# A change to a kernel

A Trainium2 kernel in raw Bass. Each change is traced through the code before it is run; then its result is given, and at the end why.

## The inputs

From the reference program:

~~~python
kernel_name = 'mk_decoder_preln_d1_seqx_r8_916a0b'
~~~

The reference program's inputs, by name, type and shape:

~~~text
x: float32 [4, 256, 256]
ctx_512: float32 [4, 256, 64]
L0_attn_W_in: float32 [4640, 256]
L0_attn_conv_w: float32 [4352, 4]
L0_attn_conv_b: float32 [4352]
L0_attn_D: float32 [32]
L0_attn_z_bias: float32 [256]
L0_attn_W_out: float32 [256, 256]
L0_xattn_W: float32 [1, 128]
L0_xattn_b: float32 [1]
L0_ffn_Wr: float32 [256, 7]
L0_ffn_br: float32 [7]
L0_ffn_gate_bias: float32 [7]
L0_ffn_Wup: float32 [7, 256, 256]
L0_ffn_bup: float32 [7, 256]
L0_ffn_Wgate: float32 [7, 256, 256]
L0_ffn_bgate: float32 [7, 256]
L0_ffn_Wdown: float32 [7, 256, 256]
L0_ffn_bdown: float32 [7, 256]
L0_ffn_Wsu: float32 [256, 256]
L0_ffn_bsu: float32 [256]
L0_ffn_Wsg: float32 [256, 256]
L0_ffn_bsg: float32 [256]
L0_ffn_Wsd: float32 [256, 256]
L0_ffn_bsd: float32 [256]
~~~

## The kernel

This version passes the check below. Parts that the changes do not touch are left out, as marked.

~~~python
from contextlib import ExitStack
import concourse.bass as bass
from concourse import mybir
P = 128
F32 = mybir.dt.float32
F32R = mybir.dt.float32r
BF16 = mybir.dt.bfloat16
ALU = mybir.AluOpType
ACT = mybir.ActivationFunctionType
AX = mybir.AxisListType
NSEQ, SEQ, DM = 4, 256, 256
T = NSEQ * SEQ // P
HALF = 512
KD = DM // P
NH, HD, NS = 32, 8, 64
PAIRS = NH // 2
TAPS = 4
C_X, C_B = 0, DM
C_C = C_B + NH * NS
C_Z = C_C + NH * NS
C_A = C_Z + DM
ZA = DM + NH
NE = 8
# ... lines 24 to 31 left out
BIAS_ROWS = 2 * 32 + NE
EARLY = 2 * HD * (PAIRS // 2 - 2)
def decoder_layer(nc, x, ctx_in, W_in, conv_w, conv_b, D, z_bias, W_out, xw, xb, Wr, br, gate_bias,
# ... lines 35 to 41 left out
    with ExitStack() as stack:
        def sb(name, shape, dt=F32):
            return stack.enter_context(nc.sbuf_tensor(name, shape, dt))
        def sem(name):
            return stack.enter_context(nc.semaphore(name))
        bank = [stack.enter_context(nc.psum_tensor(f"bank{i}", [P, HALF], F32)) for i in range(8)]
        ident = sb("ident", [P, P])
        tab = sb("tab", [ROWS, 2, P])
        carry = sb("carry", [P, 2 * P])
        earlier = sb("earlier", [P, NR, NR])
        xres = sb("xres", [P, T, DM])
# ... lines 53 to 59 left out
        uth = sb("uth", [P, KD, T * P], F32R)
        utl = sb("utl", [P, KD, T * P], F32R)
        xtok = sb("xtok", [P, T, DM])
        xsd = sb("xsd", [P, NSEQ, DM])
        xn = sb("xn", [P, T, DM])
# ... lines 65 to 67 left out
        sig = sb("sig", [P, T, DM])
# ... lines 69 to 76 left out
        w_raw = [sb(f"w_raw{i}", [P, 2, DM]) for i in range(2)]
        parts = sb("parts", [P, 4, HALF], F32R)
        wth = [parts[:, i, :].rearrange("p (a k c) -> p a k c", a=2, k=KD) for i in range(2)]
        wtl = [parts[:, 2 + i, :].rearrange("p (a k c) -> p a k c", a=2, k=KD) for i in range(2)]
        conv = [sb(f"conv{i}", [P, 2, T * P]) for i in range(2)]
# ... lines 82 to 84 left out
        with ExitStack() as scan:
            cr = [[scan.enter_context(nc.sbuf_tensor(f"cr{i}_{a}", [ROWS, 2, T, P], BF16)) for a in range(2)]
                  for i in range(2)]
            dec = [scan.enter_context(nc.sbuf_tensor(f"dec{i}", [P, HALF], F32)) for i in range(2)]
            g = [scan.enter_context(nc.sbuf_tensor(f"g{i}", [P, HALF], F32)) for i in range(2)]
        uh = sb("uh", [P, 4, HALF], F32R)
        ul = sb("ul", [P, 4, HALF], F32R)
        el = sb("el", [P, 4, HALF], F32R)
# ... lines 93 to 101 left out
        wsp = sb("wsp", [P, 2, DM])
        wzh = sb("wzh", [P, KD, DM], F32R)
        wzl = sb("wzl", [P, KD, DM], F32R)
# ... lines 105 to 107 left out
        woT = sb("woT", [P, KD, DM])
# ... lines 109 to 112 left out
        ew_raw = [sb(f"ew_raw{i}", [P, 3, KD * DM]) for i in range(2)]
        ewh = [sb(f"ewh{i}", [P, 3, KD, DM], F32R) for i in range(2)]
        ewl = [sb(f"ewl{i}", [P, 3, KD, DM], F32R) for i in range(2)]
        eh = parts
        b_rows = sb("b_rows", [2 * NE, DM])
        b_cols = sb("b_cols", [P, NE, 2, KD])
        eb = [sb(f"eb{i}", [P, 2, KD]) for i in range(2)]
        bd3 = sb("bd3", [BIAS_ROWS, DM], F32R)
        wr_raw = sb("wr_raw", [P, KD, 8])
        wrh = sb("wrh", [P, KD, 8], F32R)
# ... lines 123 to 128 left out
        prob = sb("prob", [P, T, NE])
        lgT = zT[0:NE, 0, :]
        late = xtok[:].rearrange("p t d -> p (t d)")
        gt = late[:, 0:T * NR * NR].rearrange("p (t a b) -> p t a b", t=T, a=NR)
        ge = late[:, HALF:HALF + T * NR * NR].rearrange("p (t a b) -> p t a b", t=T, a=NR)
        prob3 = late[:, 2 * HALF:2 * HALF + T * BIAS_ROWS].bitcast(F32R).rearrange("p (t r) -> p t r", t=T)
        biasT = [w[0:BIAS_ROWS, :, :].rearrange("r k d -> r (k d)") for w in (wzh, wzl)]
        bd_raw = soft[0:BIAS_ROWS, :]
        u32 = conv[0][:].rearrange("p a (b n) -> p (a b) n", n=HALF)
        e32 = conv[1][:].rearrange("p a (b n) -> p (a b) n", n=HALF)
        wz_rawz = ew_raw[0][:, 0, :].rearrange("p (a d) -> p a d", a=2)
        wz_rawa = ew_raw[0][0:NH, 1, 0:DM]
# ... lines 141 to 151 left out
        def z_part(v):
            return zT[:, v // 2, HALF * (v % 2):HALF * (v % 2 + 1)]
# ... lines 154 to 164 left out
        zsp_in, ce_half, late_gated = sem("zsp_in"), sem("ce_half"), [sem(f"late_gated{i}") for i in range(2)]
# ... lines 166 to 169 left out
        norm_done, xn_done, xn2_done = sem("norm_done"), sem("xn_done"), sem("xn2_done")
# ... lines 171 to 180 left out
        proj_done, acc_first, tap_done = sem("proj_done"), sem("acc_first"), sem("tap_done")
        expo_done, exp_done, cb_done = sem("expo_done"), sem("exp_done"), sem("cb_done")
        g_done, y_done = sem("g_done"), sem("y_done")
        b_turned, b_read, st_done, st_read = sem("b_turned"), sem("b_read"), sem("st_done"), sem("st_read")
        stT_done, stT_read = sem("stT_done"), sem("stT_read")
        inter_done, ce_done, y_read = sem("inter_done"), sem("ce_done"), sem("y_read")
# ... lines 187 to 190 left out
        lg_done, lgT_read = sem("lg_done"), sem("lgT_read")
        yz_done = sem("yz_done")
        o_done, o_read = sem("o_done"), sem("o_read")
# ... lines 194 to 202 left out
        def at_least(eng, s, n):
            if not isinstance(n, int) or n > 0:
                eng.wait_ge(s, n)
# ... lines 206 to 214 left out
        def over_experts(eng, body):
            for e in range(2):
                body(e, e // 2, e % 2)
            with eng.Fori(1, NE // 2 - 1) as k:
                body(2 * k, k, 0)
                body(2 * k + 1, k, 1)
# ... lines 221 to 231 stand in the diff
        @block.sync
        def _(sp):
            def rows(w, m):
                if isinstance(m, int) and m == 0:
                    return w[C_X:C_B].rearrange("(j r) ... -> r j ...", j=2)
                return w[C_B:C_Z].rearrange("(j r) ... -> r j ...", j=2)[bass.ds(P * (m - 1), P)]
            def load_w(m, q):
                at_least(sp, w_turned, m - 1)
                sp.dma_start(w_raw[q][:], rows(W_in, m)).then_inc(w_in[q], 16)
            def load_taps(m, q):
                at_least(sp, tap_done, 12 * (m - 1))
# ... lines 243 to 245 left out
            def load_cum(m, q):
                at_least(sp, expo_done, 4 * (m - 2))
# ... lines 248 to 255 left out
            def load_ecx(m, q):
                at_least(sp, ce_done, m - 2)
# ... lines 258 to 267 left out
            for i in range(2):
                sp.dma_start(xres[:, 4 * i:4 * i + 4, :], x_v[:, 4 * i:4 * i + 4, :]).then_inc(x_in[i], 16)
            load_w(0, 0)
            sp.dma_start(wz_rawz, W_in[C_Z:C_Z + DM, :].rearrange("(a p) d -> p a d", p=P)).then_inc(wz_in, 16)
# ... lines 272 to 285 left out
            for dst, src in ((b_rows[0:NR, :], bup), (b_rows[NR:NE, :], bsu.unsqueeze(0)),
                             (b_rows[NE:NE + NR, :], bgate), (b_rows[NE + NR:2 * NE, :], bsg.unsqueeze(0))):
# ... lines 288 to 305 left out
            for r in range(0, BIAS_ROWS, 32):
                sp.dma_start(bd_raw[r:r + NR, :], bdown).then_inc(small_in, 16)
                sp.dma_start(bd_raw[r + NR:r + NE, :], bsd.unsqueeze(0)).then_inc(small_in, 16)
# ... lines 309 to 311 left out
            def load_expert(e, q):
                at_least(sp, ewl_done, 3 * (e - 1))
                for j, w in enumerate((Wup, Wgate, Wdown)):
                    sp.dma_start(ew_raw[q][:, j, :].rearrange("p (k d) -> p k d", k=KD),
                                 w[bass.ds(e, 1), :, :].rearrange("e (k p) d -> p (e k) d", p=P)).then_inc(ew_in[q], 16)
            def load_late(p):
                r = slice(EARLY + 2 * HD * p, EARLY + 2 * HD * (p + 1))
                for i in range(4):
                    rows_i = slice(32 * i, 32 * i + 2 * HD)
                    for a, src in enumerate((zT, yD)):
                        sp.dma_start(zsp[rows_i, p, a, :].rearrange("p (h t) -> p h t", h=2),
                                     src[r, 1, :].rearrange("p (h i t) -> p i h t", h=2, i=4)[:, i]).then_inc(zsp_in, 16)
                    sp.dma_start(wsp[rows_i, p, :], woT[r, 1, :]).then_inc(zsp_in, 16)
            for n in range(1, PAIRS + 1):
# ... lines 326 to 336 left out
                if n == PAIRS - 2:
                    load_expert(1, 1)
                if n < PAIRS:
                    load_cum(n + 1, 1 - q)
                if n == PAIRS - 1:
                    sp.wait_ge(z_gated, 4)
# ... lines 343 to 348 stand in the diff
                if n < PAIRS:
                    load_ecx(n + 1, 1 - q)
                if n + 3 <= PAIRS:
# ... lines 352 to 359 stand in the diff
            load_expert(6, 0)
            at_least(sp, ewl_done, 3 * (NE - 2))
            for j, w in enumerate((Wsu, Wsg, Wsd)):
                sp.dma_start(ew_raw[1][:, j, :].rearrange("p (k d) -> p k d", k=KD),
                             w.rearrange("(k p) d -> p k d", p=P)).then_inc(ew_in[1], 16)
            for i in range(4):
                sp.wait_ge(acc_done, T * (NE - 1) + 2 * i + 2)
                sp.dma_start(out_v[:, 2 * i:2 * i + 2, :], xres[:, 2 * i:2 * i + 2, :]).then_inc(y_out, 16)
            sp.wait_ge(y_out, 64)
        @block.gpsimd
        def _(pool):
# ... lines 371 to 375 left out
            link(pool.memset(ident[:], 0.0))
            pool.affine_select(out=ident[:], in_=ident[:], compare_op=ALU.not_equal, fill=1.0,
# ... lines 378 to 394 left out
            pool.wait_ge(xn_done, 4)
# ... lines 396 to 430 left out
            for u in range(4):
                c, h = u // 2, slice(HALF * (u % 2), HALF * (u % 2 + 1))
                pool.wait_ge(tap_done, 3 * (u + 1))
                ins = pool.tensor_scalar(yD[:, c, h], conv[0][:, c, h], dcol[:, c:c + 1], None, ALU.mult)
# ... lines 435 to 451 left out
            def decay_c(n, k, q):
                pool.wait_ge(ecx_in[q], 32 * (k + q))
                pool.wait_ge(tap_done, 12 * n + 12)
                at_least(pool, inter_done, n - 1)
                odd = conv[q][:, 1, :].rearrange("p (b c t) -> p b c t", b=NSEQ, c=2)[:, :, 1, :]
                pool.tensor_tensor(ce[:], odd, ecx[q][:], ALU.mult).then_inc(ce_done, 1)
            def gate_y(k, half):
                for q in range(2):
                    pool.wait_ge(yev_out[q], 64 * (PAIRS // 4 if k == 0 else PAIRS // 2 - 1))
                r, c = slice(0, P if k == 0 else EARLY), slice(HALF * half, HALF * (half + 1))
                link(pool.tensor_tensor(yi[r, k, c], yi[r, k, c], yD[r, k, c], ALU.add))
                pool.tensor_tensor(yi[r, k, c], yi[r, k, c], zT[r, k, c], ALU.mult).then_inc(yz_done, 1)
            def gate_late():
                pool.wait_ge(y_read, PAIRS - 1)
# ... lines 466 to 468 left out
            def decay_c_half(n, q, h):
# ... lines 470 to 472 left out
                pool.wait_ge(tap_done, 12 * n + 9 + 3 * h)
                b = slice(2 * h, 2 * h + 2)
                odd = conv[q][:, 1, :].rearrange("p (b c t) -> p b c t", b=NSEQ, c=2)[:, b, 1, :]
# ... lines 476 to 480 left out
            def body(n, k, q):
# ... lines 482 to 485 left out
                for u in range(4):
# ... lines 487 to 507 left out
                    if u == 1 and not end:
                        decay_c(n, k, q)
                        if not last(n, 1):
                            at_least(pool, y_done, 4 * (n - 1))
# ... lines 512 to 516 left out
            def expert(e, k, q):
# ... lines 518 to 525 left out
                for v in ((0, 2) if isinstance(e, int) and e == NE - 1 else range(4)):
# ... lines 527 to 529 left out
                if isinstance(e, int) and e == 1:
                    pool.wait_ge(prob_done, 1)
                    pool.tensor_copy(prob3[:, :, 2 * 32:2 * 32 + NE], prob[:])
                    link(pool.tensor_copy(prob3[:, :, 0:NE], prob[:]))
                    pool.tensor_tensor(prob3[:, :, 32:32 + NE], prob[:], f32(prob3[:, :, 0:NE]),
# ... lines 535 to 537 left out
        def _(act):
# ... lines 539 to 543 left out
            def split_turned(i, b):
                h, k = i % 4 // 2, i % 2
                act.wait_ge(ut_turned, i + 1)
                act.copy(uth[:, k, HALF * h:HALF * (h + 1)], bank[b][:]).then_inc(uth_done, 1)
            def split_w(m, q):
                act.wait_ge(w_turned, m + 1)
                at_least(act, proj_done, 4 * (m - 1))
                act.copy(parts[:, q, :], bank[6][:]).then_inc(wth_done, 1)
            def first_tap(m, k, q, u):
                act.wait_ge(proj_done, 4 * m + u + 1)
                if u == 0:
                    act.wait_ge(taps_in[q], 48 * (k + 1))
                j, h = u // 2, u % 2
                act.activation(conv[q][:, j, HALF * h:HALF * (h + 1)], bank[u % 2][:], ACT.Identity,
                               bias=tap_b[q][:, j:j + 1], scale=taps[q][:, j, TAPS - 1:TAPS]).then_inc(acc_first, 1)
            def root(s, i):
# ... lines 560 to 566 stand in the diff
            def evacuate_z(v):
                act.wait_ge(z_done, v + 1)
                act.activation(z_part(v), bank[2 + v][:], ACT.Identity, bias=zbc[:, v // 2:v // 2 + 1]).then_inc(z_read, 1)
            def evacuate_x(i):
                act.wait_ge(x_turned, i + 1)
                act.copy(xtok[:, 2 * i:2 * i + 2, :].rearrange("p t d -> p (t d)"), bank[2 + i % 2][:]).then_inc(x_read, 1)
            act.preload_act_table(ACT.Sqrt)
            act.wait_ge(const_done, 2)
            act.copy(cr[1][0][STEPS:ROWS, :, :, :], rows_wide()).then_inc(cr1_done, 1)
            act.copy(cr[1][0][0:STEPS, :, :, :], steps_wide(0)).then_inc(cr1_done, 1)
            split_w(0, 0)
            for k in range(KD):
                act.wait_ge(wz_turned, k + 1)
                act.copy(wa[:, k, :], bank[4 + k][:, DM:ZA])
                act.copy(wzh[:, k, :], bank[4 + k][:, 0:DM]).then_inc(wzh_done, 1)
            root(slice(0, T), 1)
            normalise(4, range(4, 8), 1)
            act.preload_act_table_set("natural_log_exp_and_others")
            for i in range(4):
                split_turned(i, i)
# ... lines 587 to 608 left out
            act.copy(b_cols[:].rearrange("p e a k -> p k a e"),
                     bank[6][:, 0:KD * 2 * NE].rearrange("p (k a e) -> p k a e", k=KD, a=2)).then_inc(misc_read, 1)
# ... lines 611 to 614 left out
            act.copy(sdec[:].rearrange("p b h -> p (b h)"), bank[7][:, 0:P]).then_inc(cexp_done, 1)
# ... lines 616 to 618 left out
            act.copy(woT[:].rearrange("p k d -> p (k d)"), bank[7][:]).then_inc(misc_read, 1)
# ... lines 620 to 639 left out
            def evacuate_y(n, k, q):
                act.wait_ge(y_done, 4 * n)
                at_least(act, yev_out[q], 64 * (k + q - 1))
                act.copy(yev[q][:], bank[7][:, 0:2 * P]).then_inc(y_read, 1)
            def decays(n, u):
                a, b = 4 * (n - 1) + u, u % 2
                act.wait_ge(expo_done, a + 1)
                at_least(act, g_done, a - 1)
                act.activation(dec[b][:], bank[4 + b][:], ACT.Exp).then_inc(exp_done, 1)
            def copy_b(n):
                act.wait_ge(b_turned, n)
                at_least(act, stT_done, n - 1)
                act.copy(btok[:].rearrange("p b k -> p (b k)"), bank[6][:]).then_inc(b_read, 1)
            def copy_state_turned(n):
                act.wait_ge(stT_done, n)
                at_least(act, st_done, n - 1)
                act.copy(stT[:], bank[6][:, 0:P]).then_inc(stT_read, 1)
            def copy_state(n):
                act.wait_ge(st_done, n)
                at_least(act, inter_done, n - 1)
                s_v = bank[6][:, P:2 * P].rearrange("p (b r) -> p b r", b=NSEQ)[:, :, 0:2 * HD].rearrange("p b (j d) -> p b j d", j=2)
                for j in range(2):
                    r = slice(NS * j, NS * (j + 1))
                    act.copy(state[r, :, j, :], s_v[r, :, j, :]).then_inc(st_read, 1)
            def split_weights(e, q, j):
                act.copy(ewh[q][:, j, :, :].rearrange("p k d -> p (k d)"), ew_raw[q][:, j, :]).then_inc(ewh_done, 1)
# ... lines 666 to 676 left out
            def body(n, k, q):
# ... lines 678 to 681 left out
                first = isinstance(n, int) and n == 1
                decays(n, 0)
                decays(n, 1)
                if not first:
                    evacuate_y(n - 1, k + q - 1, r)
                copy_b(n)
                if first:
# ... lines 689 to 696 left out
                copy_state_turned(n)
                beside(n, m, km, r, 2)
                copy_state(n)
                if not last(n, 2):
                    split_w(n + 2, q)
                beside(n, m, km, r, 3)
            def last_pair(n):
                decays(n, 0)
# ... lines 705 to 725 stand in the diff
                    for i in range(2):
                        act.wait_ge(prob_turned, i + 1)
# ... lines 728 to 736 stand in the diff
                        act.preload_act_table(ACT.Silu)
                    act.wait_ge(up_done, 4 * e + v + 1)
                    at_least(act, e_done, 4 * (e - 1) + v + 1)
                    act.activation(u32[:, v, :], up_bank(e, v)[:], ACT.Identity,
                                   bias=eb[q][:, 0, v % 2:v % 2 + 1]).then_inc(up_read, 1)
                    if first:
                        act.wait_ge(up_read, v + 1)
                        act.copy(uh[:, v, :], u32[:, v, :]).then_inc(uh_done, 1)
                if first:
                    copy_logits(1)
                elif not (isinstance(e, int) and e == NE - 1):
                    at_least(act, down_done, 4 * e)
# ... lines 749 to 751 left out
                def round_e(v):
                    act.wait_ge(e_done, 4 * e + v + 1)
                    at_least(act, down_done, 4 * e)
                    act.copy(eh[:, v, :], e32[:, v, :]).then_inc(eh_done, 1)
                for v in range(4):
                    act.wait_ge(gate2_done, 4 * e + v + 1)
                    at_least(act, el_done, 4 * (e - 1) + v + 1)
# ... lines 759 to 763 left out
                if first:
# ... lines 765 to 768 left out
        def _(dve):
# ... lines 770 to 774 left out
            def moments(first, tiles, tile, done=None):
                for i, t in enumerate(tiles):
                    ins = dve.bn_stats(stats[:, first + i, :], tile(t))
                link(ins)
                for i in range(len(tiles)):
                    ins = dve.bn_aggr(mv[:, first + i, :], stats[:, first + i, :])
# ... lines 781 to 784 left out
            def means_by_roots(s):
                dve.scalar_tensor_tensor(out=nt1[:, s], in0=mv[:, s, 0], scalar=-1.0, in1=rstd[:, s],
                                         op0=ALU.mult, op1=ALU.mult).then_inc(norm_done, 1)
# ... lines 788 to 802 left out
            def normalise(first, tiles):
                for i, t in enumerate(tiles):
                    c = first + i
                    dve.tensor_scalar(xn[:, t, :], xres[:, t, :], mv[:, c, 0:1], rstd[:, c:c + 1],
                                      ALU.subtract, ALU.mult).then_inc(xn_done, 1)
            def rest_turned(i, b):
                h, k = i % 4 // 2, i % 2
                s = slice(HALF * h, HALF * (h + 1))
                dve.wait_ge(uth_done, i + 1)
                dve.tensor_tensor(utl[:, k, s], bank[b][:], f32(uth[:, k, s]), ALU.subtract).then_inc(utl_done, 1)
# ... lines 813 to 816 left out
            def other_taps(m, q, u, ds=range(1, TAPS)):
                j, h = u // 2, u % 2
                src = bank[u % 2][:].rearrange("p (b l) -> p b l", b=2)
                dst = conv[q][:, j, HALF * h:HALF * (h + 1)].rearrange("p (b l) -> p b l", b=2)
                if ds[0] == 1:
                    dve.wait_ge(acc_first, 4 * m + u + 1)
                for d in ds:
                    if d > 1:
                        dve.wait_ge(tap_done, 3 * (4 * m + u) + d - 1)
                    dve.scalar_tensor_tensor(
                        out=dst[:, :, d:SEQ], in0=src[:, :, 0:SEQ - d], scalar=taps[q][:, j, TAPS - 1 - d:TAPS - d],
                        in1=dst[:, :, d:SEQ], op0=ALU.mult, op1=ALU.add).then_inc(tap_done, 1)
            def from_x(t):
                dve.wait_ge(x_in[t // 4], 16)
                return xres[:, t, :]
# ... lines 832 to 834 left out
            normalise(0, range(4))
            rest_w(0, 0)
            for k in range(KD):
                dve.wait_ge(wzh_done, k + 1)
                dve.tensor_tensor(wzl[:, k, :], bank[4 + k][:, 0:DM], f32(wzh[:, k, :]), ALU.subtract).then_inc(wzl_done, 1)
            for i in range(4):
                rest_turned(i, i)
# ... lines 842 to 860 left out
            def gate_last(h):
                dve.wait_ge(y_done, 4 * (PAIRS - 1) + 2 * (h + 1))
                if h == 0:
                    dve.wait_ge(yev_out[0], 64 * (PAIRS // 2 - 1))
                    dve.wait_ge(zsp_in, 24 * 16)
                c = slice(P * h, P * (h + 1))
                dve.tensor_tensor(yev[0][:, c], y_bank(PAIRS, h)[:, c], zsp[:, 1, 1, c], ALU.add).then_inc(y_read, 1)
                dve.wait_ge(y_read, PAIRS + h)
                dve.tensor_tensor(yev[0][:, c], yev[0][:, c], zsp[:, 1, 0, c], ALU.mult).then_inc(late_gated[1], 1)
            def split_router():
# ... lines 871 to 874 left out
                dve.memset(f32(wrh[:]), 0.0)
                link(dve.memset(f32(wrl[:]), 0.0))
                link(dve.tensor_copy(wrh[:, :, 0:NR], wr_raw[:, :, 0:NR]))
                dve.tensor_tensor(wrl[:, :, 0:NR], wr_raw[:, :, 0:NR], f32(wrh[:, :, 0:NR]),
# ... lines 879 to 883 left out
            def body(n, k, q):
                for u in range(4):
                    a, b = 4 * (n - 1) + u, u % 2
                    if u % 2 == 0:
                        if u == 0:
                            other_taps(n, q, 3)
                        elif not last(n, 1):
                            other_taps(n + 1, 1 - q, 1)
# ... lines 892 to 912 stand in the diff
                return xres[:, t, :]
            def second_block(tiles):
                s = slice(tiles[0], tiles[-1] + 1)
                link(dve.tensor_scalar(nt0[:, s], rstd[:, s], 1 - P_SEM, 1.0, ALU.mult, ALU.add))
                for t in tiles:
                    dve.scalar_tensor_tensor(out=xres[:, t, :], in0=from_projection(t), scalar=nt0[:, t:t + 1],
                                             in1=sig[:, t, :], op0=ALU.mult, op1=ALU.add).then_inc(o_read, 1)
            def shifts(tiles):
                s = slice(tiles[0], tiles[-1] + 1)
                dve.scalar_tensor_tensor(out=shift[:, s], in0=mv[:, s, 0], scalar=P_SEM - 1, in1=rstd[:, s],
                                         op0=ALU.mult, op1=ALU.mult)
            dve.wait_ge(sig_scaled, 1)
            moments(0, range(4), from_projection, mv_done)
            inverse_roots(slice(0, 4), 2, lambda: gate_last(1), False)
            second_block(range(4))
# ... lines 928 to 942 stand in the diff
            def compare():
                dve.wait_ge(gate_done, 1)
                dve.wait_ge(const_done, 3)
                dve.tensor_tensor(lg[:], bank[6][:, 0:T * 8].rearrange("p (t e) -> p t e", t=T)[:, :, 0:NR],
                                  brb[:, 0:1, :].to_broadcast([P, T, NR]), ALU.add).then_inc(lg_read, 1)
                dve.wait_ge(lg_read, 1)
# ... lines 949 to 969 left out
            def accumulate_last():
                for t in range(T):
                    dve.wait_ge(down_done, 4 * (NE - 1) + t // 2 + 1)
                    dve.scalar_tensor_tensor(out=xres[:, t, :], in0=bank[4 + t // 2][:, DM * (t % 2):DM * (t % 2 + 1)],
                                             scalar=shift[:, t:t + 1], in1=xres[:, t, :],
                                             op0=ALU.add, op1=ALU.add).then_inc(acc_done, 1)
            def accumulate(e):
                for t in range(T):
                    dve.wait_ge(down_done, 4 * e + t // 2 + 1)
                    dve.scalar_tensor_tensor(out=xres[:, t, :], in0=bank[4 + t // 2][:, DM * (t % 2):DM * (t % 2 + 1)],
                                             scalar=prob[:, t, bass.ds(e, 1)], in1=xres[:, t, :],
                                             op0=ALU.mult, op1=ALU.add).then_inc(acc_done, 1)
            def expert(e, k, q):
                first, second, final = (isinstance(e, int) and e == i for i in (0, 1, NE - 1))
                for v in range(4 * (not first)):
                    dve.wait_ge(up_read, 4 * e + v + 1)
                    at_least(dve, gate2_done, 4 * e)
                    dve.tensor_copy(uh[:, v, :], u32[:, v, :]).then_inc(uh_done, 1)
                if not first:
                    accumulate(e - 1)
                if not (first or final):
# ... lines 991 to 994 left out
                for v in range(4):
                    if first and v == 2:
# ... lines 997 to 1003 left out
                if first:
# ... lines 1005 to 1007 left out
            dve.wait_ge(acc_done, T * (NE - 1))
            accumulate_last()
        @block.tensor
        def _(pe):
            def high_first(dst, highs, lows, before):
                for i, (left, right) in enumerate(highs):
                    before(i)
                    pe.matmul(dst, left, right, start=(i == 0), stop=False)
                for i, (left, right) in enumerate(lows):
# ... lines 1017 to 1019 left out
            def three(dst, passes, n, begun=False, ends=True):
                for k in range(n):
                    for i, (left, right) in enumerate(passes(k)):
                        ins = pe.matmul(dst, left, right, start=(k == 0 and i == 0 and not begun), stop=(ends and k == n - 1 and i == 2))
                return ins
            def turn_w(m, k, q, waits):
                pe.wait_ge(w_in[q], 16 * (k + 1))
                waits()
                for j in range(2):
                    for d in range(KD):
                        c = (2 * j + d) * P
                        ins = pe.transpose(bank[6][:, c:c + P], w_raw[q][:, j, d * P:(d + 1) * P], ident[:])
                ins.then_inc(w_turned, 1)
            def project_pass(m, q, u, i):
                j, h, k = u // 2, u % 2, i // 3
                if i == 0:
# ... lines 1036 to 1039 left out
                    at_least(pe, tap_done, 3 * (4 * m + u - 1))
                w = (wth, wth, wtl)[i % 3][q][:, j, k, :]
                x_t = (uth, utl, uth)[i % 3][:, k, HALF * h:HALF * (h + 1)]
                ins = pe.matmul(bank[u % 2][:], w, x_t, start=(i == 0), stop=(i == 3 * KD - 1))
                if i == 3 * KD - 1:
                    ins.then_inc(proj_done, 1)
            def project(m, q, u):
                for i in range(3 * KD):
                    project_pass(m, q, u, i)
            def turn_tokens(i, b):
                h, k = i % 4 // 2, i % 2
# ... lines 1051 to 1058 stand in the diff
            def keep_warm(b, operand, count):
                for _ in range(count):
                    pe.matmul(bank[b][:, 0:operand.shape[1]], operand[:, 0:P], operand, start=True, stop=True)
            pe.wait_ge(const_done, 1)
            turn_w(0, 0, 0, lambda: None)
            pe.wait_ge(wz_in, 32)
            for k in range(KD):
                for j in range(2):
                    pe.transpose(bank[4 + k][:, j * P:(j + 1) * P], wz_rawz[:, j, k * P:(k + 1) * P], ident[:])
                pe.transpose(bank[4 + k][:, DM:ZA], wz_rawa[:, k * P:(k + 1) * P], ident[0:NH, 0:NH]).then_inc(wz_turned, 1)
            keep_warm(7, ident[:], 6)
            for i in range(4):
                turn_tokens(i, i)
            turn_w(1, 0, 1, lambda: pe.wait_ge(wtl_done, 1))
            def project_z(v):
                c, h = slice(P * (v // 2), P * (v // 2 + 1)), slice(HALF * (v % 2), HALF * (v % 2 + 1))
                three(bank[2 + v][:], lambda k: [(wzh[:, k, c], uth[:, k, h]), (wzh[:, k, c], utl[:, k, h]),
                                                 (wzl[:, k, c], uth[:, k, h])], KD).then_inc(z_done, 1)
            def project_a():
                pe.wait_ge(wzl_done, KD)
                pe.wait_ge(utl_done, 4)
                for k in range(KD):
                    for i, u in enumerate((uth, utl)):
# ... lines 1082 to 1086 left out
            def turn_x(i):
                pe.wait_ge(tap_done, 9 + 3 * (i // 2))
                at_least(pe, x_read, i - 1)
                for t in range(2):
                    for c in range(2):
                        col = (2 * t + c) * P
                        ins = pe.transpose(bank[2 + i % 2][:, col:col + P],
                                           conv[0][:, c, (2 * i + t) * P:(2 * i + t + 1) * P], ident[:])
# ... lines 1095 to 1111 left out
            for k in range(KD):
                ins = pe.transpose(bank[6][:, k * 2 * NE:(k + 1) * 2 * NE], b_rows[:, k * P:(k + 1) * P], ident[0:2 * NE, 0:2 * NE])
# ... lines 1114 to 1118 left out
            pe.transpose(bank[7][:, 0:P], sdecT[:], ident[:]).then_inc(sdec_turned, 1)
# ... lines 1120 to 1124 left out
            for k in range(KD):
                for j in range(2):
                    c = (2 * k + j) * P
                    ins = pe.transpose(bank[7][:, c:c + P], wo_raw[:, j, k * P:(k + 1) * P], ident[:])
            ins.then_inc(misc_turned, 1)
            pe.wait_ge(z_read, 4)
            def weigh(n, q, u):
                a, h, j = 4 * (n - 1) + u, u // 2, u % 2
                pe.wait_ge(g_done, a + 1)
                if u == 0:
                    pe.wait_ge(xp_done, n)
                    at_least(pe, y_read, n - 1)
                    if isinstance(n, int) and n == 1:
                        pe.wait_ge(misc_read, 2)
                first = u == 0 or (isinstance(n, int) and n == PAIRS and u == 2)
                final = u == 3 or (isinstance(n, int) and n == PAIRS and u == 1)
                for i in range(4):
                    ins = pe.matmul(y_bank(n, h)[32 * i:32 * i + 2 * HD, P * h:P * (h + 1)], xp[q][:, 4 * h + i, j, :],
                                    g[j][:, i * P:(i + 1) * P], start=first, stop=final)
                ins.then_inc(y_done, 1)
            def new_state(n, q):
                pe.wait_ge(b_read, n)
                pe.wait_ge(xp_done, n)
                for b in range(NSEQ):
                    ins = pe.matmul(bank[6][32 * b:32 * (b + 1), 0:P], xs[q][:, b, :], btok[:, b, :], start=True, stop=True)
                ins.then_inc(stT_done, 1)
            def turn_state(n):
                pe.wait_ge(stT_read, n)
                pe.transpose(bank[6][:, P:2 * P], stT[:], ident[:]).then_inc(st_done, 1)
            def from_state(n, h):
# ... lines 1155 to 1158 left out
                elif h == 0:
                    pe.wait_ge(ce_done, n)
                for b in (2 * h, 2 * h + 1):
                    p0 = 32 * (2 * (b % 2) + 1)
                    ins = pe.matmul(y_bank(n, h)[p0:p0 + 2 * HD, P * h:P * (h + 1)],
                                    state[:, b, :, :].rearrange("p j d -> p (j d)"), ce[:, b, :], start=False, stop=False)
# ... lines 1165 to 1179 stand in the diff
                pe.matmul(o_tile(t), yi[r, k, t * P:(t + 1) * P], woT[r, k, :], start=False, stop=False)
            def late_onto_o(p, t):
                pe.wait_ge(late_gated[p], 1 if p == 0 else t // 4 + 1)
                if p == 0:
# ... lines 1184 to 1190 stand in the diff
                h, j = u // 2, u % 2
                if u == 0:
                    pe.wait_ge(cum_in[q], 80 * (k + q))
                at_least(pe, exp_done, 4 * (n - 1) + u - 1)
                for a in range(2):
                    ins = pe.matmul(bank[4 + j][NS * a:NS * (a + 1), :], cl[q][:, j, NS * a:NS * (a + 1)],
                                    cr[q][a][:, j, 4 * h:4 * h + 4, :].rearrange("p t k -> p (t k)"), start=True, stop=True)
# ... lines 1198 to 1209 stand in the diff
                pe.wait_ge(wtl_done, min(n + 2, PAIRS + 1) if isinstance(n, int) else n + 2)
                for i in range(NSEQ):
                    ins = pe.transpose(bank[6][:, i * P:(i + 1) * P], conv[q][:, 0, 2 * i * P:(2 * i + 1) * P], ident[:])
                ins.then_inc(b_turned, 1)
            def passes(m, q, u, span):
                for i in span:
                    project_pass(m, q, u, i)
            def body(n, k, q):
# ... lines 1218 to 1224 left out
                if not (isinstance(n, int) and n == 1):
                    weigh(n - 1, r, 3)
# ... lines 1227 to 1229 left out
                weigh(n, q, 0)
# ... lines 1231 to 1234 left out
                weigh(n, q, 1)
                new_state(n, q)
                passes(m, r, 2, range(6))
                turn_state(n)
                passes(m, r, 3, range(4))
                weigh(n, q, 2)
                pe.wait_ge(st_read, 2 * n)
                if not last(n, 2):
                    turn_w(n + 2, k + 1, q, lambda: None)
                from_state(n, 0)
# ... lines 1245 to 1288 stand in the diff
                for v in tiles:
                    n, m = v // 2, v % 2
                    s = slice(HALF * n, HALF * (n + 1))
                    c = slice(P * m, P * (m + 1))
                    at_least(pe, silu2_done, 4 * (e - 1) + v + 1)
                    def before(i):
                        if isinstance(e, int) and e == 0 and m == 0:
                            if i in (0, 2):
                                pe.wait_ge(uth_done, 5 + 2 * n + i // 2)
                            elif i >= 4:
                                pe.wait_ge(utl_done, 5 + 2 * n + i - 4)
                    high_first(up_bank(e, v)[:], [(w[q][:, 0, k, c], uth[:, k, s]) for k in range(KD) for w in (ewh, ewl)],
                               [(ewh[q][:, 0, k, c], utl[:, k, s]) for k in range(KD)], before).then_inc(up_done, 1)
            def gate(e, q, tiles=range(4)):
                pe.wait_ge(ewl_done, 3 * e + 2)
                for v in tiles:
                    n, m = v // 2, v % 2
                    c = slice(P * m, P * (m + 1))
                    pe.wait_ge(up_read, 4 * e + v + 1)
                    def before(i):
                        if m == 0 and i in (0, 2):
                            pe.wait_ge(uh_done, 4 * e + 2 * n + i // 2 + 1)
                        elif m == 0 and i >= 4:
                            pe.wait_ge(ul_done, 4 * e + 2 * n + i - 3)
                    high_first(up_bank(e, v)[:], [(w[q][:, 1, k, c], uh[:, 2 * n + k, :]) for k in range(KD) for w in (ewh, ewl)],
                               [(ewh[q][:, 1, k, c], ul[:, 2 * n + k, :]) for k in range(KD)], before).then_inc(gate2_done, 1)
            def down(e, q):
                pe.wait_ge(ewl_done, 3 * e + 3)
                end = isinstance(e, int) and e == NE - 1
                for t in range(T * end):
                    if t % 2 == 0:
                        pe.wait_ge(acc_done, T * (e - 1) + t + 2)
                    pe.matmul(bank[4 + t // 2][:, DM * (t % 2):DM * (t % 2 + 1)], biasT[t // 4][:, t % 4 * P:(t % 4 + 1) * P], bd3[:],
                              start=(t % 2 == 0), stop=False)
                for t in range(T):
                    n = t // 4
                    if t % 4 == 0 and isinstance(e, int) and e == NE - 1:
                        pe.wait_ge(el_done, 4 * e + n + 1)
                        pe.wait_ge(el_last, n + 1)
                    elif t % 4 == 0:
                        pe.wait_ge(el_done, 4 * e + 2 * n + 2)
                    if t % 2 == 0:
# ... lines 1331 to 1333 left out
                        if not end:
                            at_least(pe, acc_done, T * (e - 1) + t + 2)
                    s = slice((t % 4) * P, (t % 4 + 1) * P)
                    dst = bank[4 + t // 2][:, DM * (t % 2):DM * (t % 2 + 1)]
                    ins = three(dst, lambda k: [(eh[:, 2 * n + k, s], ewh[q][:, 2, k, :]), (eh[:, 2 * n + k, s], ewl[q][:, 2, k, :]),
                                           (el[:, 2 * n + k, s], ewh[q][:, 2, k, :])], KD, end, t % 2 or not end)
                    if t % 2:
                        ins.then_inc(down_done, 1)
            def logits(i):
# ... lines 1343 to 1349 stand in the diff
                for t in range(T):
                    ins = pe.transpose(bank[6][:, t * 8:(t + 1) * 8], lgT[:, t * P:(t + 1) * P], ident[0:NE, 0:NE])
                ins.then_inc(gate_done, 1)
            def turn_prob():
                pe.wait_ge(prob3_done, 1)
                for i in range(2):
                    for t in range(4):
                        ins = pe.transpose(bank[4 + i][0:BIAS_ROWS, t * P:(t + 1) * P], f32(prob3[:, 4 * i + t, :]), ident[:])
                    ins.then_inc(prob_turned, 1)
            def expert(e, k, q):
# ... lines 1360 to 1369 stand in the diff
                    gate(0, 0, range(2, 4))
                else:
                    if isinstance(e, int) and e == NE - 2:
                        pe.wait_ge(acc_done, T * (NE - 3))
                        turn_prob()
                    up(e, q)
                    if isinstance(e, int) and e == NE - 2:
# ... lines 1377 to 1379 left out
                    gate(e, q)
            over_experts(pe, expert)
            down(NE - 1, 1)
# ... lines 1383 to 1386 left out
_OUTS = [((NSEQ, SEQ, DM), 'float32')]
def kernel(**inputs):
# ... lines 1389 to 1398 left out
    for i, (shape, dtype) in enumerate(_OUTS):
# ... lines 1400 to 1405 left out
~~~

## The check

Each version is built for the chip and then run in the instruction-level simulator with its race detector on. The run must end, and the outputs must be finite and agree with the reference within bounds. A version can fail by a data race, a semaphore race, a deadlock, NaN or inf, wrong values, a read of memory that it has not written, or a refusal by the build. The simulator fills memory that was never written with NaN and refuses most reads of bytes that still belong to an earlier tile.

## Change 1, to the kernel above

~~~diff
--- before.py
+++ after.py
@@ -221,11 +221,9 @@
             for e in range(NE - 2, NE):
                 body(e, e // 2, e % 2)
         def o_tile(t):
-            return bank[(2, 3, 4, 5, 0, 1, 6, 7)[t]][:, 0:DM]
+            return bank[(0, 4)[t // 4] + t % 4 // 2][:, DM * (t % 2):DM * (t % 2 + 1)]
         def y_bank(n, h):
             return bank[6] if isinstance(n, int) and n == PAIRS and h else bank[7]
-        def cb_bank(n, h, j):
-            return bank[j] if isinstance(n, int) and n == PAIRS and h else bank[2 + j]
         def up_bank(e, v):
             return bank[2 + v] if isinstance(e, int) and e == 0 else bank[v]
         block = stack.enter_context(nc.Block())
@@ -343,6 +341,7 @@
                     sp.wait_ge(y_init, 1)
                     sp.wait_ge(misc_read, 2)
                     load_late(0)
+                    load_late(1)
                 if 1 < n < PAIRS:
                     sp.wait_ge(y_read, n - 1)
                     place_y(n - 1, 1 - q, yev_out[1 - q])
@@ -352,8 +351,6 @@
                     load_w(n + 3, 1 - q)
                 if n + 2 <= PAIRS:
                     load_taps(n + 2, q)
-                if n == PAIRS - 1:
-                    load_late(1)
             with sp.Fori(1, 3) as k:
                 load_expert(2 * k, 0)
                 load_expert(2 * k + 1, 1)
@@ -560,7 +557,7 @@
                 act.wait_ge(mv_done, i)
                 act.activation(rstd[:, s], mv[:, s, 1], ACT.Sqrt, bias=EPS).then_inc(root_done, 1)
             def normalise(c, tiles, rounds):
-                act.wait_ge(norm_done, min(rounds, 2))
+                act.wait_ge(norm_done, rounds)
                 for i, t in enumerate(tiles):
                     act.activation(xn[:, t, :], xres[:, t, :], ACT.Identity, bias=nt1[:, c + i:c + i + 1],
                                    scale=rstd[:, c + i:c + i + 1]).then_inc(xn2_done, 1)
@@ -705,21 +702,21 @@
                 decays(n, 1)
                 evacuate_y(n - 1, PAIRS // 2 - 1, 1)
                 copy_b(n)
+                copy_state_turned(n)
                 decays(n, 2)
-                copy_state_turned(n)
+                copy_state(n)
                 decays(n, 3)
-                copy_state(n)
                 act.preload_act_table(ACT.Sqrt)
             over_pairs(act, body)
             root(slice(0, 4), 2)
             root(slice(T, T + 4), 3)
-            normalise(T, range(2), 3)
-            split_turned(4, 4)
-            split_turned(5, 5)
+            normalise(T, range(4), 2)
             root(slice(4, 8), 4)
+            split_turned(4, 6)
+            split_turned(5, 7)
             def copy_logits(i):
                 act.wait_ge(lg_done, i + 1)
-                act.copy(lgT[:, HALF * i:HALF * (i + 1)], bank[(4, 0)[i]][0:NE, :]).then_inc(lgT_read, 1)
+                act.copy(lgT[:, HALF * i:HALF * (i + 1)], bank[i][0:NE, :]).then_inc(lgT_read, 1)
             def expert(e, k, q):
                 first = isinstance(e, int) and e == 0
                 if isinstance(e, int) and e == NE - 2:
@@ -728,9 +725,9 @@
                         act.copy(biasT[i], bank[4 + i][0:BIAS_ROWS, :]).then_inc(prob_read, 1)
                 act.wait_ge(eb_done, e + 1)
                 for v in range(4):
-                    if first and v == 1:
+                    if first and v == 2:
                         root(slice(T + 4, 2 * T), 5)
-                    if first and v == 2:
+                        normalise(T + 6, range(6, 8), 3)
                         copy_logits(0)
                         split_turned(6, 6)
                         split_turned(7, 7)
@@ -892,21 +889,21 @@
                     dve.wait_ge(exp_done, a + 1)
                     dve.wait_ge(cb_done, 2 * (n - 1) + u // 2 + 1)
                     at_least(dve, y_done, a - 1)
-                    dve.scalar_tensor_tensor(out=g[b][:], in0=dec[b][:], scalar=1.0, in1=cb_bank(n, u // 2, b)[:],
+                    dve.scalar_tensor_tensor(out=g[b][:], in0=dec[b][:], scalar=1.0, in1=bank[2 + b][:],
                                              op0=ALU.min, op1=ALU.mult).then_inc(g_done, 1)
                     if u % 2 and not last(n, 1):
                         other_taps(n + 1, 1 - q, u - 1)
                     if u == 3 and not last(n, 2):
                         rest_w(n + 2, q)
+                    if u == 1 and isinstance(n, int) and n == PAIRS:
+                        gate_last(0)
                     if u == 3 and isinstance(n, int) and n == 1:
                         sum_context()
                     if isinstance(n, int) and n == PAIRS - 4 and u == 3:
                         split_router()
-                if isinstance(n, int) and n == PAIRS:
-                    gate_last(0)
             over_pairs(dve, body)
             def from_projection(t):
-                dve.wait_ge(o_done, t + 1)
+                dve.wait_ge(o_done, t - t % 2 + 2)
                 return o_tile(t)
             def from_residual(t):
                 dve.wait_ge(o_read, t + 1)
@@ -928,15 +925,14 @@
             moments(T, range(4), from_residual, mv_done)
             inverse_roots(slice(T, T + 4), 3)
             shifts(range(4))
-            normalise(T + 2, range(2, 4))
             moments(4, range(4, 8), from_projection, mv_done)
-            rest_turned(4, 4)
-            rest_turned(5, 5)
             inverse_roots(slice(4, 8), 4, None, False)
+            rest_turned(4, 6)
+            rest_turned(5, 7)
             second_block(range(4, 8))
             moments(T + 4, range(4, 8), from_residual, mv_done)
             inverse_roots(slice(T + 4, 2 * T), 5)
-            normalise(T + 4, range(4, 8))
+            normalise(T + 4, range(4, 6))
             rest_turned(6, 6)
             rest_turned(7, 7)
             shifts(range(4, 8))
@@ -1051,8 +1047,8 @@
                 if i < 4:
                     pe.wait_ge((xn_done, xn2_done)[h], 4)
                 else:
-                    pe.wait_ge(xn_done, 6 + 4 * h)
-                    pe.wait_ge(xn2_done, 6)
+                    pe.wait_ge(xn2_done, 8 + 2 * h)
+                    at_least(pe, xn_done, 6 * h)
                 for t in range(4):
                     ins = pe.transpose(bank[b][:, t * P:(t + 1) * P], xn[:, 4 * h + t, k * P:(k + 1) * P], ident[:])
                 ins.then_inc(ut_turned, 1)
@@ -1165,15 +1161,11 @@
                 if h == 1:
                     ins.then_inc(inter_done, 1)
             def residual(t):
-                if t < 2:
-                    pe.wait_ge(g_done, 4 * (PAIRS - 1) + t + 1)
-                elif t < 4:
-                    pe.wait_ge(exp_done, 4 * (PAIRS - 1) + t + 1)
-                elif t < 6:
-                    pe.wait_ge(g_done, 4 * (PAIRS - 1) + t - 1)
+                if t < 4:
+                    pe.wait_ge(tap_done, 12 * PAIRS + 9 + 3 * (t // 2))
                 else:
-                    pe.wait_ge(y_read, PAIRS + 7 - t)
-                pe.matmul(o_tile(t), ident[:], xres[:, t, :], start=True, stop=False)
+                    pe.wait_ge(exp_done, 4 * (PAIRS - 1) + t // 2 + 1)
+                pe.matmul(o_tile(t), ident[:], xres[:, t, :], start=(t % 2 == 0), stop=False)
             def onto_o(k, t):
                 pe.wait_ge(yz_done, 2 * k + t // 4 + 1)
                 r = slice(0, P if k == 0 else EARLY)
@@ -1184,7 +1176,7 @@
                     pe.wait_ge(zsp_in, 24 * 16)
                 r = slice(32 * (t % 4), 32 * (t % 4) + 2 * HD)
                 ins = pe.matmul(o_tile(t), yev[1 - p][r, P * (t // 4):P * (t // 4 + 1)], wsp[r, p, :],
-                                start=False, stop=(p == 1))
+                                start=False, stop=(p == 1 and t % 2 == 1))
                 if p == 1:
                     ins.then_inc(o_done, 1)
             def exponents(n, k, q, u):
@@ -1198,12 +1190,12 @@
                 ins.then_inc(expo_done, 1)
             def b_dot_c(n, q, h):
                 pe.wait_ge(tap_done, 12 * n + (9, 12)[h])
-                at_least(pe, g_done, 4 * (n - 1) + (0 if isinstance(n, int) and n == PAIRS else 2 * h))
+                at_least(pe, g_done, 4 * (n - 1) + 2 * h)
                 for i in range(4):
                     s = slice((4 * h + i) * P, (4 * h + i + 1) * P)
                     for j in range(2):
                         r = slice(NS * j, NS * (j + 1))
-                        ins = pe.matmul(cb_bank(n, h, j)[:, i * P:(i + 1) * P], conv[q][r, 0, s], conv[q][r, 1, s],
+                        ins = pe.matmul(bank[2 + j][:, i * P:(i + 1) * P], conv[q][r, 0, s], conv[q][r, 1, s],
                                         start=True, stop=True)
                 ins.then_inc(cb_done, 1)
             def turn_b(n, q):
@@ -1245,44 +1237,42 @@
                 from_state(n, 1)
                 passes(m, r, 3, range(4, 6))
             def last_pair(n, k, q):
+                def project_out(tiles):
+                    for t in tiles:
+                        residual(t)
+                        for k in range(KD):
+                            onto_o(k, t)
+                def late_parts(tiles):
+                    for t in tiles:
+                        for p in range(2):
+                            late_onto_o(p, t)
                 exponents(n, k, q, 0)
                 exponents(n, k, q, 1)
                 b_dot_c(n, q, 0)
                 weigh(n - 1, 1 - q, 3)
                 turn_b(n, q)
+                project_out((0, 1))
+                weigh(n, q, 0)
+                new_state(n, q)
                 exponents(n, k, q, 2)
                 exponents(n, k, q, 3)
+                turn_state(n)
                 b_dot_c(n, q, 1)
-                new_state(n, q)
-                weigh(n, q, 0)
-                turn_state(n)
                 from_state(n, 0)
                 weigh(n, q, 1)
-                for t in range(4):
-                    residual(t)
-                for k in range(KD):
-                    for t in range(4):
-                        onto_o(k, t)
-                for p in range(2):
-                    for t in range(4):
-                        late_onto_o(p, t)
+                project_out((2, 3))
+                late_parts(range(4))
                 weigh(n, q, 2)
                 from_state(n, 1)
                 weigh(n, q, 3)
-                for t in (4, 5, 7, 6):
-                    residual(t)
-                    onto_o(0, t)
-                    onto_o(1, t)
-                for p in range(2):
-                    for t in range(4, 8):
-                        late_onto_o(p, t)
+                project_out(range(4, 8))
+                late_parts(range(4, 8))
             over_pairs(pe, body)
             up_weights = ewh[0][:, 0, :, :].rearrange("p k d -> p (k d)")
             pe.wait_ge(ewl_done, 3)
-            pe.wait_ge(o_read, 1)
-            keep_warm(2, up_weights, 9)
-            turn_tokens(4, 4)
-            turn_tokens(5, 5)
+            keep_warm(2, up_weights, 15)
+            turn_tokens(4, 6)
+            turn_tokens(5, 7)
             keep_warm(2, up_weights, 3)
             def up(e, q, tiles=range(4)):
                 pe.wait_ge(ewl_done, 3 * e + 1)
@@ -1343,7 +1333,7 @@
                 pe.wait_ge(wr_done, 1)
                 pe.wait_ge(utl_done, 6 + 2 * i)
                 s = slice(HALF * i, HALF * (i + 1))
-                three(bank[(4, 0)[i]][0:NE, :], lambda k: [(wrh[:, k, :], uth[:, k, s]), (wrh[:, k, :], utl[:, k, s]),
+                three(bank[i][0:NE, :], lambda k: [(wrh[:, k, :], uth[:, k, s]), (wrh[:, k, :], utl[:, k, s]),
                                                        (wrl[:, k, :], uth[:, k, s])], KD).then_inc(lg_done, 1)
             def turn_logits():
                 pe.wait_ge(lgT_read, 2)
@@ -1360,10 +1350,10 @@
                 if isinstance(e, int) and e == 0:
                     up(0, 0, range(2))
                     logits(0)
+                    gate(0, 0, range(1))
                     turn_tokens(6, 6)
                     turn_tokens(7, 7)
-                    gate(0, 0, range(2))
-                    pe.wait_ge(lgT_read, 1)
+                    gate(0, 0, range(1, 2))
                     up(0, 0, range(2, 4))
                     logits(1)
                     turn_logits()
~~~

### Trace

1. Hunks in order.
- `o_tile`: tiles 0-3 in banks 0,1 and tiles 4-7 in banks 4,5, two per bank. `cb_bank` is gone.
- SP: `load_late(1)` directly follows `load_late(0)` (`zsp`, `wsp`, `zsp_in`).
- ACT `normalise` waits `norm_done >= rounds`.
- ACT `last_pair` reorders state copies and `decays`. It normalises tiles 0-3, then roots 4. Splits read banks 6,7 and logits banks 0,1.
- ACT expert 0: root 5 and normalising of tiles 6,7 at v==2.
- DVE: `in1=bank[2 + b]`, `gate_last(0)` after u==1, `o_done` rounded to pairs.
- DVE tail: no normalise of tiles 2,3; turned rests after root 4, banks 6,7; normalise only 4,5.
- PE: `turn_tokens` counts, `residual` waits and start, stop on odd tiles, `b_dot_c` bank and wait.
- PE `last_pair` order, `keep_warm` without `o_read`, logits banks, expert 0 order.

2. Two tiles per bank. For bank 0, `residual(0)` has start=True and clears bits for the bank's four quadrants. `onto_o` adds to columns 0:256. `residual(1)` has start=False on columns 256:512, whose bits are clear, so it overwrites. Could a later start erase tile 0's bits before its late parts? Between `project_out((0,1))` and `late_parts`, PE writes banks 7, 6, 4, 5, 2, 3 and then bank 1; no start lands in bank 0. The Trainium skill's PSUM page makes `first_mm` clear bits, not data, over the bank and written quadrants, so both sums survive. Stop only on the odd tile ends each bank; that flag has no effect on the chip by the same page. Closed for the values.

3. Release of those banks. Projection u uses bank u%2, and `tap_done` rises 3 per u. Last m=16: after u=2, 192+9=201; after u=3, 204. `residual(0)` waits 201 (bank 0) and `residual(2)` waits 204 (bank 1). Each DVE tap waits `acc_first`, so ACT's read is past too. `residual(4)` waits `exp_done` 60+3, the bank 4 read of u=2; `residual(6)` waits 64, bank 5. All match.

4. `b_dot_c` for n=16, h=1 writes banks 2,3 after `g_done` 62, meaning both h=0 reads are finished. DVE g for u=1 needs `y_done >= 60`, which is `weigh(15, ..., 3)`, already earlier on PE. No cycle.

5. Last pair cycle check. PE: `project_out((0,1))`, weigh 0, `new_state`, exponents 2 and 3, `turn_state`, `b_dot_c` 1, `from_state` 0, weigh 1. ACT: decays 0,1, evacuate 15, `copy_b`, `copy_state_turned`, decays 2, `copy_state`, decays 3. Weigh 0 needs `y_read` 15, given by ACT before any new-state wait. Exponents 2,3 need `exp_done` 61,62, from decays 0,1. `turn_state` needs `stT_read` 16, ahead of decays 2. `from_state(0)` follows without needing decays 3. DVE g u=3 needs `exp_done` 64, which ACT reaches after `copy_state`, whose `st_done` came from `turn_state`. Closed.

6. `gate_last(0)` at u==1 blocks DVE until `y_done` 62, which is weigh 1. Weigh 1 needs `g_done` 62, issued before the gate. PE then needs `late_gated[1]` 1 for tiles 0-3, supplied by this gate; weigh 2 needs `g_done` 63, DVE's next. The gate reads bank 7, while weigh 2 and 3 of pair 16 use `y_bank` = bank 6. Its `yev_out[0]` 64*7 counts pairs 2..14. Its `y_read` increment cannot stand in for ACT's fifteenth, because weigh 0 waits `y_read` 15 first. Closed.

7. Does the early `onto_o(1, 0)` form a cycle? It waits `yz_done` 3, from Pool's `gate_y(1, 0)`, now needed before weigh(16,0). The visible waits of `gate_y` are `yev_out` for pairs 13,14; `place_y(14)` needs `y_read` 14, all earlier. The calling lines for Pool's last pair are left out, so whether a wait on pair 16's `y_done` precedes it cannot be seen. The visible waits of `decay_c_half` are taps of m=16, which DVE makes at u=0 or earlier. No printed line closes a cycle.

8. `load_late(1)` early. It reads rows 112:128 of `zT`, `yD`, `woT`, guarded by the same `z_gated`, `y_init`, `misc_read` waits as `load_late(0)`. Destinations have a separate p index. The visible users wait 24*16 for all 24 DMAs; `gate_late`'s own wait is left out. The two batches were not separated by a completion wait before either, so the overlap on `zsp_in` is not new.

9. DVE reads of pairs: `from_projection(0)` and (1) wait `o_done` 2; (6),(7) wait 8. PE increments once per tile in order, so a bank is read only after both its tiles are finished. `late_parts(range(4))` finishes bank 0 before bank 1; no shared-bank read during a write. `gate_last(1)` runs inside root round 2, after DVE has tiles 0-3, needs `y_done` 64, and gives the second `late_gated[1]` for tiles 4-7.

10. Counts of the norms. Initial: `xn_done` 4, `xn2_done` 4. ACT adds tiles 0-3: 8. `turn_tokens(4)` and (5) wait `xn2_done` 8 and nothing else. ACT adds 6,7: 10; DVE adds 4,5: 6. `turn_tokens(6)` and (7) wait 10 and 6. Exact. `norm_done`: one initial round, 2 from `inverse_roots(..., 3)`, and the calls for 2 and 4 pass False. The call for 5 has the same form as that for 3, giving 3; the function body is left out. Columns T+6, T+7 of `nt1` lie in slice(T+4, 2T). Consistent.

11. Tail banks. Removed `o_read` 1: `keep_warm` now writes bank 2, last read by g u=2, and weigh 2 waited `g_done` 63. Bank 6 for `turn_tokens(4)` was read by `gate_last(1)`, before `norm_done` 2 and so before `xn2_done` 8. Bank 7 was read by `gate_last(0)`. `logits(0)` in bank 0 comes after the same `xn2_done` 8, hence after `second_block(range(4))`. `turn_tokens(6, 6)` reuses bank 6 after `logits(0)` waited `utl_done` 6, covering ACT and DVE reads.

12. Bank 4 for `up(0, 0, range(2,4))` needs `second_block(range(4, 8))` done. `xn2_done` 10 implies `norm_done` 3, after that block. The removed `lgT_read` 1 protected logits in bank 4; they are now in bank 0, which `turn_logits` (`lgT_read` 2) releases before expert 1.

13. Expert 0 cycle. PE `gate(0, 0, range(1))` now precedes `turn_tokens(6)`. It waits `up_read` 1, `uh_done` 1,2 and `ul_done` 1,2. ACT does `uh` 0,1 before its v==2 block. If DVE produced `ul` inside its expert, it would sit behind `rest_turned(6, 6)` and the machine would stop. The producer of `ul` is left out; DVE's visible expert makes only `uh` and accumulations, and Pool's expert has an unprinted stretch ahead of its own v loop. No printed line puts `ul` on DVE. ACT's root 5 needs `mv_done` 5, which DVE reaches after `rest_turned(5, 7)`, fed by splits before expert 0. No visible cycle.

14. Forecast: banks, counts and orders that can be traced agree. The riskiest new access is the pair of tiles sharing bank 0, closed by `start=(t % 2 == 0)` with the `tap_done` 201 wait. The remaining risk is a deadlock in the left-out Pool order or the `ul` producer. A pass is expected.

Verdict before the run: it passes the check (chance of passing: 80 in 100).

### Result

The version failed with a data race.

~~~text
PsumBankConflict: PSUM bank conflict (core 0): PE WRITE(bank0) and the earlier PE WRITE(bank0) both use PSUM bank 0, partitions 0-31, and nothing orders them: the earlier instruction is PE instruction #1419 and engine PE is only synchronized with PE instructions through #1411. PSUM collision: two Tensor Engine matmuls from different row tiles (stationary operands at SBUF partitions 0 and 32, tiling mode 32x128) write the same PSUM bank quadrant (partitions 0-127 and 0-127) without ordering. The PE array runs different row tiles of one tiling mode concurrently; on trn2 this is NRT error 1004 (PSUM_COLLISION) at 4 or more fp32 columns per matmul and silently wrong sums at 1-2 columns.
Prior Instruction I-3965 :  PE Matmult wait:S[late_gated1]>=1 out=[dt.float32@bank0_set:[[512, 128], [1, 256]]] in=[dt.float32@wsp_set+256:[[512, 16], [1, 256]], dt.float32@yev0_set:[[256, 16], [1, 128]]] start_tensor_calc=False stop_tensor_calc=False tile_size=(32, 128) tile_position=(0, 0)  update:S[o_done]++1
Current Instruction I-3968 :  PE Matmult wait:S[zsp_in]>=384 out=[dt.float32@bank0_set+256:[[512, 128], [1, 256]]] in=[dt.float32@wsp_set+16384:[[512, 16], [1, 256]], dt.float32@yev1_set+8192:[[256, 16], [1, 128]]] start_tensor_calc=False stop_tensor_calc=False tile_size=(32, 128) tile_position=(32, 0) 
~~~

## Trying a fix

The current instruction, I-3968, reads wsp and yev1 from row tile 32: it is `late_onto_o(0, 1)`. The earlier one, I-3965 (#1419), reads wsp and yev0 from row tile 0: it is `late_onto_o(1, 0)`. Both write bank0, columns 256:512 and 0:256, and PE is synchronized only through #1411. `r` starts at `32 * (t % 4)`, so adjacent tiles use different row tiles. The changed `return` of `o_tile` set this off by putting each such pair in one bank; queue order does not order row tiles. Tiles 2/3, 4/5 and 6/7 share banks 1, 4 and 5 in the same way. Each odd tile must wait until its even neighbour has completed. `late_parts` issues tiles in order and `o_done` rises once per tile, so count t supplies this for all four pairs and keeps the paired layout.

~~~diff
--- before.py
+++ after.py
@@ -1245,4 +1245,6 @@
                 def late_parts(tiles):
                     for t in tiles:
+                        if t % 2:
+                            pe.wait_ge(o_done, t)
                         for p in range(2):
                             late_onto_o(p, t)
~~~

Tiles 1, 3, 5 and 7 wait for `o_done` 1, 3, 5 and 7, reached exactly when all earlier tiles have finished their p=1 matmul. Those increments precede the wait on PE, so it adds no cycle, and later increments are ordered after it. Both parts of one tile share a row tile. No space or count changes. What remains is a fault that this early stop hid, chiefly the left-out `ul` producer or Pool order; a pass remains likelier. Chance of passing: 77 in 100.

The patched version passed the check.

The run confirms that waiting on `o_done` t before each odd tile orders the pairs in banks 0, 1, 4 and 5, and that no second fault appeared in the check; the patched version was not run on a chip. The patch cures the fault and keeps two tiles per bank. It gives up the overlap inside a pair, and tile 2 now queues behind tile 1's wait, although its bank differs. The left-out `ul` producer and Pool order caused no failure.

## Why change 1 failed

The deciding rule is in the message and in the Trainium skill's PSUM page: two TensorE writes from different row tiles of one tiling mode may not be in one bank and quadrant at once. Disjoint columns do not help. Before the change the same rows were used, but `o_tile` gave each tile its own bank. That page reports error 1004 at 4 or more fp32 columns; these matmuls write 256. On trn2 the run can end with that error, since nothing keeps the two writes apart.

The trace in hindsight. Step 2 went wrong. It asked only whether a later start could erase tile 0's bits, and ended "so both sums survive" and "Closed for the values". That two writes of one engine into one bank need no further order was assumed. The bit arithmetic was right but did not answer this hazard, although the page it cited also rules on row tiles.

Step 9 looked at bank 0 again, but only for reads: "no shared-bank read during a write". Step 14 named the shared bank as the riskiest access and closed it with a start flag and a `tap_done` wait, neither of which orders tile 0's late matmuls against tile 1's. The diff prints `r = slice(32 * (t % 4), 32 * (t % 4) + 2 * HD)`, so t=0 and t=1 could have been put through it and through the new `o_tile` together.

The deadlocks that steps 13 and 14 left open in left-out lines did not appear when the patched version ran.

To carry over. When a change packs several matmul outputs into one PSUM bank, list each matmul's stationary start partition and height: where two of them come from different row tiles of one tiling mode and write the same bank and quadrant, the first must have completed before the second starts, by a semaphore wait, a chain of them or an explicit drain, even in disjoint columns on one engine.
